# A trial crossbar-transpose DMA of part of X on the sync queue, with its own SBUF buffer and semaphore

A Trainium2 kernel in raw Bass, reviewed for correctness before it was run.

## The reference

~~~python
import numpy as np
import jax
import jax.numpy as jnp
def _softmax(x, axis=-1):
    return jax.nn.softmax(x, axis=axis)
def _gelu(x):
    return jax.nn.gelu(x, approximate=True)
def _silu(x):
    return jax.nn.silu(x)
def _sigmoid(x):
    return jax.nn.sigmoid(x)
def _layernorm(x, axis=-1, eps=1e-05):
    m = jnp.mean(x, axis=axis, keepdims=True)
    v = jnp.var(x, axis=axis, keepdims=True)
    return (x - m) / jnp.sqrt(v + eps)
def _scatter_add(tgt, idx, src, axis=0):
    return tgt.at[idx].add(src)
def _segment_sum(src, seg, n):
    return jax.ops.segment_sum(src, seg, n)
kernel_name = 'mk_macaron_d2_jaxref_r8_ed6a13'
def setup_inputs(seed: int=0):
    np.random.seed(seed)
    _w = jnp.asarray
    def _L0_attn_setup():
        import jax, jax.numpy as jnp
        import numpy as np
        B, S, D = (2, 256, 256)
        H, KVH, DH = (16, 4, 128)
        WIN = 128
        THETA = 10000.0
        def _rotate_half(t):
            half = t.shape[-1] // 2
            return jnp.concatenate([-t[..., half:], t[..., :half]], axis=-1)
        def _rope_tables(seq_len, head_dim, theta, dtype):
            inv_freq = 1.0 / theta ** (jnp.arange(0, head_dim, 2, dtype=jnp.float32) / head_dim)
            freqs = jnp.arange(seq_len, dtype=jnp.float32)[:, None] * inv_freq[None, :]
            cos = jnp.repeat(jnp.cos(freqs), 2, axis=-1).astype(dtype)
            sin = jnp.repeat(jnp.sin(freqs), 2, axis=-1).astype(dtype)
            return (cos[None, :, None, :], sin[None, :, None, :])
        key = jax.random.key(seed)
        ks = jax.random.split(key, 5)
        return {'x': jax.random.normal(ks[0], (B, S, D), dtype=jnp.float32), 'Wq': jax.random.normal(ks[1], (H * DH, D), dtype=jnp.float32) * 0.02, 'Wk': jax.random.normal(ks[2], (KVH * DH, D), dtype=jnp.float32) * 0.02, 'Wv': jax.random.normal(ks[3], (KVH * DH, D), dtype=jnp.float32) * 0.02, 'Wo': jax.random.normal(ks[4], (D, H * DH), dtype=jnp.float32) * 0.02}
    _L0_attn_in = _L0_attn_setup()
    def _L0_ffn_setup():
        import jax, jax.numpy as jnp
        import numpy as np
        HIDDEN = 256
        INTER = 1024
        BATCH, LOCAL_SEQ = (2, 512)
        key = jax.random.key(seed)
        k1, k2, k3 = jax.random.split(key, 3)
        h_shard = jax.random.normal(k1, (BATCH, LOCAL_SEQ, HIDDEN), dtype=jnp.float32)
        w_gate_up = jax.random.normal(k2, (2 * INTER, HIDDEN), dtype=jnp.float32) * 0.02
        w_down = jax.random.normal(k3, (HIDDEN, INTER), dtype=jnp.float32) * 0.02
        return {'h_shard': h_shard, 'w_gate_up': w_gate_up, 'w_down': w_down}
    _L0_ffn_in = _L0_ffn_setup()
    def _L1_attn_setup():
        import jax, jax.numpy as jnp
        import numpy as np
        ROPE_THETA = 10000.0
        def _apply_rope(x, theta=ROPE_THETA):
            L, d_k = (x.shape[-2], x.shape[-1])
            inv_freq = 1.0 / theta ** (jnp.arange(0, d_k, 2, dtype=jnp.float32) / d_k)
            ang = jnp.arange(L, dtype=jnp.float32)[:, None] * inv_freq[None, :]
            ang = jnp.repeat(ang, 2, axis=-1)
            xr = x.reshape(x.shape[:-1] + (d_k // 2, 2))
            rot = jnp.stack((-xr[..., 1], xr[..., 0]), axis=-1).reshape(x.shape)
            return x * jnp.cos(ang) + rot * jnp.sin(ang)
        key = jax.random.key(seed)
        k1, k2, k3 = jax.random.split(key, 3)
        B, L, D = (2, 256, 256)
        std_qkv = np.sqrt(2.0 / (D + 3 * D)).astype(np.float32)
        std_o = np.sqrt(2.0 / (D + D)).astype(np.float32)
        return {'x': jax.random.normal(k1, (B, L, D), dtype=jnp.float32), 'W_qkv': jax.random.normal(k2, (3 * D, D), dtype=jnp.float32) * std_qkv, 'W_o': jax.random.normal(k3, (D, D), dtype=jnp.float32) * std_o}
    _L1_attn_in = _L1_attn_setup()
    def _L1_ffn_setup():
        import jax, jax.numpy as jnp
        import numpy as np
        B, S, H = (2, 128, 256)
        E, K = (8, 2)
        I = 176
        IS = 704
        WSCALE = 0.02
        key = jax.random.key(seed)
        ks = jax.random.split(key, 9)
        f32 = jnp.float32
        return {'hidden_states': jax.random.normal(ks[0], (B, S, H), dtype=f32), 'gate_w': jax.random.normal(ks[1], (E, H), dtype=f32) * WSCALE, 'w_gate': jax.random.normal(ks[2], (E, H, I), dtype=f32) * WSCALE, 'w_up': jax.random.normal(ks[3], (E, H, I), dtype=f32) * WSCALE, 'w_down': jax.random.normal(ks[4], (E, I, H), dtype=f32) * WSCALE, 'sw_gate': jax.random.normal(ks[5], (H, IS), dtype=f32) * WSCALE, 'sw_up': jax.random.normal(ks[6], (H, IS), dtype=f32) * WSCALE, 'sw_down': jax.random.normal(ks[7], (IS, H), dtype=f32) * WSCALE, 'shared_gate_w': jax.random.normal(ks[8], (H, 1), dtype=f32) * WSCALE}
    _L1_ffn_in = _L1_ffn_setup()
    _d = {'L0_attn_x': _L0_attn_in['x'], 'L0_attn_Wq': _L0_attn_in['Wq'], 'L0_attn_Wk': _L0_attn_in['Wk'], 'L0_attn_Wv': _L0_attn_in['Wv'], 'L0_attn_Wo': _L0_attn_in['Wo'], 'L0_ffn_w_gate_up': _L0_ffn_in['w_gate_up'], 'L0_ffn_w_down': _L0_ffn_in['w_down'], 'L1_attn_W_qkv': _L1_attn_in['W_qkv'], 'L1_attn_W_o': _L1_attn_in['W_o'], 'L1_ffn_gate_w': _L1_ffn_in['gate_w'], 'L1_ffn_w_gate': _L1_ffn_in['w_gate'], 'L1_ffn_w_up': _L1_ffn_in['w_up'], 'L1_ffn_w_down': _L1_ffn_in['w_down'], 'L1_ffn_sw_gate': _L1_ffn_in['sw_gate'], 'L1_ffn_sw_up': _L1_ffn_in['sw_up'], 'L1_ffn_sw_down': _L1_ffn_in['sw_down'], 'L1_ffn_shared_gate_w': _L1_ffn_in['shared_gate_w']}
    _x0 = _d['L0_attn_x']
    _d['L0_attn_x'] = jax.random.normal(jax.random.fold_in(jax.random.key(seed), 1), (4, 256, 256), dtype=_x0.dtype)
    del _x0
    return _d
def reference(L0_attn_x, L0_attn_Wq, L0_attn_Wk, L0_attn_Wv, L0_attn_Wo, L0_ffn_w_gate_up, L0_ffn_w_down, L1_attn_W_qkv, L1_attn_W_o, L1_ffn_gate_w, L1_ffn_w_gate, L1_ffn_w_up, L1_ffn_w_down, L1_ffn_sw_gate, L1_ffn_sw_up, L1_ffn_sw_down, L1_ffn_shared_gate_w):
    def _L0_attn_ref(x, Wq, Wk, Wv, Wo):
        import jax, jax.numpy as jnp
        import numpy as np
        B, S, D = (2, 256, 256)
        H, KVH, DH = (16, 4, 128)
        WIN = 128
        THETA = 10000.0
        def _rotate_half(t):
            half = t.shape[-1] // 2
            return jnp.concatenate([-t[..., half:], t[..., :half]], axis=-1)
        def _rope_tables(seq_len, head_dim, theta, dtype):
            inv_freq = 1.0 / theta ** (jnp.arange(0, head_dim, 2, dtype=jnp.float32) / head_dim)
            freqs = jnp.arange(seq_len, dtype=jnp.float32)[:, None] * inv_freq[None, :]
            cos = jnp.repeat(jnp.cos(freqs), 2, axis=-1).astype(dtype)
            sin = jnp.repeat(jnp.sin(freqs), 2, axis=-1).astype(dtype)
            return (cos[None, :, None, :], sin[None, :, None, :])
        b, s, _ = x.shape
        q = (x @ Wq.T).reshape(b, s, H, DH)
        k = (x @ Wk.T).reshape(b, s, KVH, DH)
        v = (x @ Wv.T).reshape(b, s, KVH, DH)
        cos, sin = _rope_tables(s, DH, THETA, x.dtype)
        q = q * cos + _rotate_half(q) * sin
        k = k * cos + _rotate_half(k) * sin
        groups = H // KVH
        k = jnp.repeat(k, groups, axis=2)
        v = jnp.repeat(v, groups, axis=2)
        q = q.transpose(0, 2, 1, 3)
        k = k.transpose(0, 2, 1, 3)
        v = v.transpose(0, 2, 1, 3)
        scale = DH ** (-0.5)
        scores = jnp.einsum('bhqd,bhkd->bhqk', q, k) * scale
        iq = jnp.arange(s)[:, None]
        ik = jnp.arange(s)[None, :]
        mask = iq >= ik - WIN
        scores = jnp.where(mask[None, None, :, :], scores, jnp.float32(-jnp.inf).astype(scores.dtype))
        attn = jax.nn.softmax(scores, axis=-1)
        out = jnp.einsum('bhqk,bhkd->bhqd', attn, v)
        out = out.transpose(0, 2, 1, 3).reshape(b, s, H * DH)
        return out @ Wo.T
    def _L0_ffn_ref(h_shard, w_gate_up, w_down):
        import jax, jax.numpy as jnp
        import numpy as np
        HIDDEN = 256
        INTER = 1024
        BATCH, LOCAL_SEQ = (2, 512)
        batch, local_seq, hidden = h_shard.shape
        gate_up = jnp.einsum('bsh,oh->bso', h_shard, w_gate_up)
        gate, up = jnp.split(gate_up, 2, axis=-1)
        h = jax.nn.silu(gate) * up
        out = jnp.einsum('bsi,hi->bsh', h, w_down)
        return out
    def _L1_attn_ref(x, W_qkv, W_o):
        import jax, jax.numpy as jnp
        import numpy as np
        ROPE_THETA = 10000.0
        def _apply_rope(x, theta=ROPE_THETA):
            L, d_k = (x.shape[-2], x.shape[-1])
            inv_freq = 1.0 / theta ** (jnp.arange(0, d_k, 2, dtype=jnp.float32) / d_k)
            ang = jnp.arange(L, dtype=jnp.float32)[:, None] * inv_freq[None, :]
            ang = jnp.repeat(ang, 2, axis=-1)
            xr = x.reshape(x.shape[:-1] + (d_k // 2, 2))
            rot = jnp.stack((-xr[..., 1], xr[..., 0]), axis=-1).reshape(x.shape)
            return x * jnp.cos(ang) + rot * jnp.sin(ang)
        B, L, D = x.shape
        H = 16
        dh = D // H
        qkv = jnp.einsum('bld,ed->ble', x, W_qkv)
        q, k, v = jnp.split(qkv, 3, axis=-1)
        q = q.reshape(B, L, H, dh).transpose(0, 2, 1, 3)
        k = k.reshape(B, L, H, dh).transpose(0, 2, 1, 3)
        v = v.reshape(B, L, H, dh).transpose(0, 2, 1, 3)
        q = _apply_rope(q)
        k = _apply_rope(k)
        scale = 1.0 / np.sqrt(dh).astype(np.float32)
        att = jnp.einsum('bhqd,bhkd->bhqk', q, k) * scale
        causal = jnp.tril(jnp.ones((L, L), dtype=bool))
        att = jnp.where(causal, att, -jnp.inf)
        p = jax.nn.softmax(att, axis=-1)
        y = jnp.einsum('bhqk,bhkd->bhqd', p, v)
        y = y.transpose(0, 2, 1, 3).reshape(B, L, D)
        return jnp.einsum('bld,ed->ble', y, W_o)
    def _L1_ffn_ref(hidden_states, gate_w, w_gate, w_up, w_down, sw_gate, sw_up, sw_down, shared_gate_w):
        import jax, jax.numpy as jnp
        import numpy as np
        B, S, H = (2, 128, 256)
        E, K = (8, 2)
        I = 176
        IS = 704
        WSCALE = 0.02
        x = hidden_states
        logits = jnp.einsum('bsh,eh->bse', x, gate_w)
        probs = jax.nn.softmax(logits, axis=-1)
        top_w, top_i = jax.lax.top_k(probs, K)
        top_w = top_w / jnp.sum(top_w, axis=-1, keepdims=True)
        onehot = jax.nn.one_hot(top_i, E, dtype=x.dtype)
        combine = jnp.einsum('bsk,bske->bse', top_w, onehot)
        g = jnp.einsum('bsh,ehi->besi', x, w_gate)
        u = jnp.einsum('bsh,ehi->besi', x, w_up)
        h = jax.nn.silu(g) * u
        expert_out = jnp.einsum('besi,eih->besh', h, w_down)
        moe_out = jnp.einsum('besh,bse->bsh', expert_out, combine)
        sh = jax.nn.silu(x @ sw_gate) * (x @ sw_up)
        shared_out = sh @ sw_down
        shared_gate = jax.nn.sigmoid(x @ shared_gate_w)
        return moe_out + shared_out * shared_gate
    x = L0_attn_x
    x = x + 0.5 * _L0_ffn_ref(_layernorm(x, axis=-1), L0_ffn_w_gate_up, L0_ffn_w_down)
    x = x + _L0_attn_ref(_layernorm(x, axis=-1), L0_attn_Wq, L0_attn_Wk, L0_attn_Wv, L0_attn_Wo)
    x = x + 0.5 * _L0_ffn_ref(_layernorm(x, axis=-1), L0_ffn_w_gate_up, L0_ffn_w_down)
    x = x + 0.5 * _L1_ffn_ref(_layernorm(x, axis=-1), L1_ffn_gate_w, L1_ffn_w_gate, L1_ffn_w_up, L1_ffn_w_down, L1_ffn_sw_gate, L1_ffn_sw_up, L1_ffn_sw_down, L1_ffn_shared_gate_w)
    x = x + _L1_attn_ref(_layernorm(x, axis=-1), L1_attn_W_qkv, L1_attn_W_o)
    x = x + 0.5 * _L1_ffn_ref(_layernorm(x, axis=-1), L1_ffn_gate_w, L1_ffn_w_gate, L1_ffn_w_up, L1_ffn_w_down, L1_ffn_sw_gate, L1_ffn_sw_up, L1_ffn_sw_down, L1_ffn_shared_gate_w)
    return x
_drawn_inputs = setup_inputs
def setup_inputs(seed=0):
    import zlib
    import numpy as np
    out = dict(_drawn_inputs(seed))
    spreads = {}
    factors = {'L0_attn_Wq': 8.0,
     'L0_attn_Wk': 8.0,
     'L1_ffn_gate_w': 6.73,
     'L1_ffn_w_gate': 5.908,
     'L1_ffn_w_up': 5.846,
     'L1_ffn_w_down': 5.842,
     'L1_ffn_sw_gate': 4.041,
     'L1_ffn_sw_up': 4.018,
     'L1_ffn_sw_down': 4.016,
     'L1_ffn_shared_gate_w': 8.0}
    for name, (base, spread) in spreads.items():
        noise = np.random.default_rng([zlib.crc32(name.encode()), seed]).standard_normal(out[name].shape)
        drawn = base * np.exp(spread * noise) if base else spread * noise
        out[name] = jnp.asarray(drawn.astype(out[name].dtype))
    for name, factor in factors.items():
        out[name] = (out[name] * factor).astype(out[name].dtype)
    return out
~~~

## The kernel before

This version passed the check below.

Parts that the change does not touch are left out, as marked.

~~~python
import math
from contextlib import ExitStack
import concourse.bass as bass
from concourse import mybir
P = 128
D = 256
KD = D // P
NB = 4
S = 256
TOK = NB * S
TT = TOK // P
HALF = TOK // 2
TPH = HALF // P
UPH = 2
INTER = 1024
JF = INTER // P
E, I_EXP, I_SH = 8, 176, 704
JM = -(-(E * I_EXP + I_SH) // P)
assert (E * I_EXP + I_SH) % P == P // 2
JS = 6
EXP_TILES = E * I_EXP // P
assert EXP_TILES * P == E * I_EXP and EXP_TILES + JS == JM
GATES = E + 1
KH = I_EXP // 2
NBK = 2 * TOK // P + E - 1
ROWS = (E + 1) * TOK
PRE = {2: 2, 3: 3}
ROW = D + 2
G_N, N_N = 2 * 2 * I_EXP, 2 * D
GLU = 3 * D
H0, KV0 = 16, 4
GRP = H0 // KV0
SC0 = P ** -0.5
NS0 = 2 * H0
RU = KV0 + H0
# ... lines 36 to 40 left out
EPS = 1e-5
SX = 2.0 ** 6
SW = 2.0 ** 10
SH = 2.0 ** 5
SQ = 2.0 ** 4
SP = 2.0 ** 10
A_N, B_N, C_N, D_N = GLU + D, 4 * D, GLU, D
F32, F16, BF16, I32 = mybir.dt.float32, mybir.dt.float16, mybir.dt.bfloat16, mybir.dt.int32
ALU = mybir.AluOpType
ACT = mybir.ActivationFunctionType
AX = mybir.AxisListType
PASSES = ((0, 0), (0, 1), (1, 0))
def pieces(size):
    n, found = 0, []
    while n < E * I_EXP:
        run = min(P - n % P, size - n % size)
        found.append((n // P, n % P, run, n // size, n % size))
        n += run
    return found
def macaron(nc, x_in, wa_in, wb_in, wc_in, wd_in, wg_in, rope0_in, rope1_in, mask_in, idf_in,
            tri_in, sel_in, out):
    ds = bass.ds
    ctx = ExitStack()
    with ctx:
        def sb(name, shape, dt):
            return ctx.enter_context(nc.sbuf_tensor(name, shape, dt))
        def sem(name):
            return ctx.enter_context(nc.semaphore(name))
        WA = sb("WA", [P, A_N * (JF + 1)], F32)
        WB = sb("WB", [P, B_N * (JF + 1)], F32)
        WC = sb("WC", [P, C_N * (JS + 1)], F32)
        WE = sb("WE", [P, G_N * (E + 1)], F32)
        WD = WB[:, 0:D_N * 9]
        WA16 = WA[:, 0:A_N * JF].bitcast(F16).rearrange("p (c s n) -> p c s n", c=JF, s=2)
        WB16 = WB[:, 0:B_N * JF].bitcast(F16).rearrange("p (h s n) -> p h s n", h=H0, s=2)
        WC16 = WC[:, 0:C_N * JS].bitcast(F16).rearrange("p (c s n) -> p c s n", c=JS, s=2)
        WE16 = WE[:, 0:G_N * E].bitcast(F16).rearrange("p (e k s n) -> p e k s n", e=E, k=2, s=2)
        WN = WB[:, D_N * 9:D_N * 9 + N_N * (E + 1)]
        WN16 = WN[0:KH, 0:N_N * E].bitcast(F16).rearrange("p (e k s n) -> p e k s n", e=E, k=2, s=2)
        WD16 = WB[:, 0:D_N * 8].bitcast(F16).rearrange("p (c s n) -> p c s n", c=8, s=2)
        WGR = sb("WGR", [P, KD, 16], F32)
        WGS = sb("WGS", [P, 2, KD, 16], F16)
        X = sb("X", [P, TT, D], F32)
        XT = sb("XT", [P, 2, KD, TOK], F16)
        XN = sb("XN", [P, NB, 2, ROW], F32)
        BST = sb("BST", [P, NB, 2, 6], F32)
        MV = sb("MV", [P, NB, 2, 2], F32)
        RSTD = sb("RSTD", [P, NB, 2, 2], F32)
        NHALF = sb("NHALF", [P, 2], F32)
        T1 = sb("T1", [P, 2, HALF], F32)
        T2 = sb("T2", [P, 2, HALF], F32)
        T3 = sb("T3", [P, HALF], F32)
        NK0 = 2 * KV0 * HALF
        KVR = sb("KVR", [P, NK0 + 2 * TT * KV0 * P], F16)
        KT0 = KVR[:, 0:NK0].rearrange("p (s g t) -> p s g t", s=2, g=KV0)
        V0 = KVR[:, NK0:].rearrange("p (s t n) -> p s t n", s=2, t=TT)
        KZ1 = KVR[:, 0:H1 * HALF].rearrange("p (h t) -> p h t", h=H1)
        QT1 = KVR[:, H1 * HALF:].rearrange("p (h t) -> p h t", t=HALF)
        ARENA = sb("ARENA", [P, 3584], F32)
        PR0 = ARENA[:, 0:1024].rearrange("p (a n) -> p a n", a=2)
        PT0 = ARENA[:, 1024:2048].bitcast(F16).rearrange("p (a s n) -> p a s n", a=2, s=2)
        OT0 = ARENA[:, 2048:2560].bitcast(F16).rearrange("p (a s n) -> p a s n", a=2, s=2)
        QT0 = ARENA[:, 2560:3584].bitcast(F16).rearrange("p (a s n) -> p a s n", a=2, s=2)
        HH = ARENA[:, 0:1024].bitcast(F16).rearrange("p (a s n) -> p a s n", a=2, s=2)
        QK1 = ARENA[:, 0:2048].bitcast(F16).rearrange("p (a h n) -> p a h n", a=2, h=2 * H1)
        PR1 = ARENA[:, 0:1536].rearrange("p (a n) -> p a n", a=2)
        PT1 = ARENA[:, 1536:3072].bitcast(F16).rearrange("p (a s n) -> p a s n", a=2, s=2)
        ROUT = sb("ROUT", [P, 1536], F32)
        RC = ROUT[:, 0:512].rearrange("p (a t e f) -> p a t e f", a=2, t=TPH, e=E)
        RL = ROUT[:, 512:576].rearrange("p (t n) -> p t n", t=TPH)
        RE = ROUT[:, 576:832].rearrange("p (a t n) -> p a t n", a=4, t=TPH)
        EQ = ROUT[:, 832:896].rearrange("p (k t e) -> p k t e", k=2, t=TPH)
        EX = ROUT[:, 896:960].rearrange("p (k t e) -> p k t e", k=2, t=TPH)
        SL = ROUT[:, 960:1024].rearrange("p (k t e) -> p k t e", k=2, t=TPH)
        SLB = ROUT[:, 1024:1056].rearrange("p (t e) -> p t e", t=TPH)
        SF = ROUT[:, 1056:1064].rearrange("p (k t) -> p k t", k=2)
        EK = ROUT[:, 1064:1072].rearrange("p (k t) -> p k t", k=2)
        DEN = ROUT[:, 1072:1080].rearrange("p (k t) -> p k t", k=2)
        FULL = ROUT[:, 1088:1152].rearrange("p (e j) -> p e j", e=E)
        NBE, FIRST, ENDS = (ROUT[:, 1152 + 8 * i:1160 + 8 * i] for i in range(3))
        PAST = ROUT[:, 1184:1376].rearrange("p (b e) -> p b e", e=E)
        BLK = ROUT[:, 1376:1424].rearrange("p (a b) -> p a b", a=2)
        BOF = ROUT[:, 1424:1448]
        MSK = sb("MSK", [P, TT, E], F16)
        IDX = sb("IDX", [P, 2, TT], I32)
        TBL = sb("TBL", [P, 2, 24], I32)
        DIX = sb("DIX", [P, 24], I32)
        IDP = sb("IDP", [P, ROWS // P + TT], I32)
        FREE = sb("FREE", [P, ROWS // P], F32)
        WK = sb("WK", [P, 2, TT], F32)
        SG = sb("SG", [P, TT], F32)
        IOT = sb("IOT", [P, 32], I32)
        KB = sb("KB", [P, 32], F32)
        K128 = sb("K128", [P, E], F32)
        K1024 = sb("K1024", [P, E], F32)
        ST = sb("ST", [P, 2, 4, 2], F32)
        MB1 = sb("MB1", [P, 2, 4], BF16)
        R1 = sb("R1", [P, 2, 4], F32)
        VB1 = WA[:, 0:TT * H1 * VC1].bitcast(F16).rearrange("p (s t h n) -> p s t h n", s=2, t=TT, h=H1)
        O1S = WA[:, 2304:2304 + TT * D].rearrange("p (t n) -> p t n", t=TT)
        XB = WA[:, 4352:4352 + 3 * ROW].rearrange("p (i n) -> p i n", i=3)
        YB = WA[:, 5132:5900].rearrange("p (i n) -> p i n", i=3)
        XTB = WA[:, 5900:6412].bitcast(F16).rearrange("p (a s k t) -> p a s k t", a=2, s=2, k=KD)
        HTB = WA[0:KH, 6412:6924].bitcast(F16).rearrange("p (a s k t) -> p a s k t", a=2, s=2, k=2)
        YG = [w[:, 6928:8976].rearrange("p (u t k n) -> p u t k n", u=UPH, t=2, k=2) for w in (WA, WB)]
        XS = [nc.dram_tensor(f"xs_rows{m}", [ROWS, ROW], F32, kind="Internal").ap() for m in range(2)]
        YT = nc.dram_tensor("yt_rows", [2 * ROWS + 2 * TOK, D], F32, kind="Internal").ap()
        ROPE0 = sb("ROPE0", [P, 2, S], F32)
        ROPE1 = sb("ROPE1", [P, 2, 2, DH1], F32)
        MASK = sb("MASK", [P, P], BF16)
        IDH = sb("IDH", [P, P], F16)
        IDB = sb("IDB", [P, P], BF16)
        IDF = sb("IDF", [P, P], F32)
        ZERO = sb("ZERO", [P, P], F16)
        SWT = sb("SWT", [P, 1], F32)
        LNSP = sb("LNSP", [P, 1], F32)
        LNSP2 = sb("LNSP2", [P, 1], F32)
        TRI = sb("TRI", [P, E, E], F32)
        ONES = sb("ONES", [P, 512], F16)
        LOW = sb("LOW", [P, P], F16)
        PS = ctx.enter_context(nc.psum_tensor("PS", [P, 8, 512], F32))
        GATE, UP = (4, 7), 5
        TXB, GUB, THB, YBK = 0, (4, 5), 1, (6, 7)
        QB, OB = 4, 7
        dma_x = [sem(f"dma_x{i}") for i in range(2)]
        dma_a = [sem(f"dma_a{i}") for i in range(5)]
        dma_b = [sem(f"dma_b{i}") for i in range(1)]
        dma_c, dma_g, dma_n, dma_z = (sem(n) for n in ("dma_c", "dma_g", "dma_n", "dma_z"))
        dma_d, dma_out = sem("dma_d"), sem("dma_out")
        dma_id, dma_wg, dma_const = (sem(n) for n in ("dma_id", "dma_wg", "dma_const"))
        dma_mask, narrowed = sem("dma_mask"), sem("narrowed")
        zeroed, table = sem("zeroed"), sem("table")
        w_scaled, w_lo_pool = sem("w_scaled"), sem("w_lo_pool")
        w_hi, w_lo, wg_hi, wg_lo = (sem(n) for n in ("w_hi", "w_lo", "wg_hi", "wg_lo"))
        x_sum, bn_half, bn_done = sem("x_sum"), sem("bn_half"), sem("bn_done")
        var_scaled, rstd_done, xn_done = sem("var_scaled"), sem("rstd_done"), sem("xn_done")
        turned, turned_hi, turned_lo = sem("turned"), sem("turned_hi"), sem("turned_lo")
        gate_done, up_done = sem("gate_done"), sem("up_done")
        tanh_done, gated, up_mul = sem("tanh_done"), sem("gated"), sem("up_mul")
        hid_hi, hid_lo, down_done = sem("hid_hi"), sem("hid_lo"), sem("down_done")
        logits, max_route, route, route_act = sem("logits"), sem("max_route"), sem("route"), sem("route_act")
        route_diff, sel_done, prefixed, slotted = (sem(n) for n in ("route_diff", "sel_done", "prefixed", "slotted"))
        idx_done, table_done, x_part = sem("idx_done"), sem("table_done"), sem("x_part")
        rows_zero, iota_done, base_set = sem("rows_zero"), sem("iota_done"), sem("base_set")
        dix_done = sem("dix_done")
        scattered = [sem(f"scattered{i}") for i in range(2)]
        gathered = [sem(f"gathered{i}") for i in range(NB)]
        xb_in = [sem(f"xb_in{i}") for i in range(3)]
        yb_out = [sem(f"yb_out{i}") for i in range(3)]
        xb_turned, xtb_hi, xtb_lo, gu_done = (sem(n) for n in ("xb_turned", "xtb_hi", "xtb_lo", "gu_done"))
        gu_tanh, gu_gated, he_done, he_turned = (sem(n) for n in ("gu_tanh", "gu_gated", "he_done", "he_turned"))
        htb_hi, htb_lo, ye_done, ye_copied = (sem(n) for n in ("htb_hi", "htb_lo", "ye_done", "ye_copied"))
        rope_in, rope_swap, rope_cos, rope_sin = (sem(n) for n in ("rope_in", "rope_swap", "rope_cos", "rope_sin"))
        rope_sum, rope_hi, rope_lo = sem("rope_sum"), sem("rope_hi"), sem("rope_lo")
        v_in, v_hi, v_lo = sem("v_in"), sem("v_hi"), sem("v_lo")
        scores, max_done, shift_done = sem("scores"), sem("max_done"), sem("shift_done")
        exp_done, recip_done, norm_done = sem("exp_done"), sem("recip_done"), sem("norm_done")
        pt_done, pt_hi, pt_lo = sem("pt_done"), sem("pt_hi"), sem("pt_lo")
        pv_done, ot_hi, ot_lo, proj_done = sem("pv_done"), sem("ot_hi"), sem("ot_lo"), sem("proj_done")
        kz_zero, ones_set = sem("kz_zero"), sem("ones_set")
        qk1_in, v1_in, v1_hi, v1_lo = sem("qk1_in"), sem("v1_in"), sem("v1_hi"), sem("v1_lo")
        rope1_mul, rope1_sum, qk1_hi, qk1_lo = (sem(n) for n in ("rope1_mul", "rope1_sum", "qk1_hi", "qk1_lo"))
        qk1_turned, q1_copied, k1_copied = sem("qk1_turned"), sem("q1_copied"), sem("k1_copied")
        scores1, shift1_done, shifted1 = (sem(n) for n in ("scores1", "shift1_done", "shifted1"))
        exp1_done, pt1_done, pt1_hi, pt1_lo = (sem(n) for n in ("exp1_done", "pt1_done", "pt1_hi", "pt1_lo"))
        pv1_done, recip1_done, o1_done, proj1_done = (sem(n) for n in ("pv1_done", "recip1_done", "o1_done", "proj1_done"))
        block = ctx.enter_context(nc.Block())
        def after(eng, semaphore, count):
            if not isinstance(count, int) or count > 0:
                eng.wait_ge(semaphore, count)
        TILES = [JF, JF, JS, JS]
        STEPS = [0, 2 * JF, 4 * JF, 4 * JF + 2 * JS, 4 * JF + 4 * JS]
        GLU_TURN, GLU_OF = [0, 2, 3, 6], [0, 2, 3, 5]
        Y_SCALE = [0.5 / (SH * SW), 1.0 / (SQ * SW), 0.5 / (SH * SW), 0.5 / (SH * SW), 1.0 / (SQ * SW),
                   0.5 / (SH * SW)]
        TURNS = [(n, h) for n in range(5) for h in range(2)] + [(5, 0), (6, 0), (5, 1), (6, 1)]
        NORMS = [t for t in TURNS if t[0] != 5]
        ROUTED = [(3, 0), (3, 1), (6, 0), (6, 1)]
        def turn_count(n, u):
            return UPH * TURNS.index((n, u // UPH)) + u % UPH
        def norm_count(n, u):
            return UPH * NORMS.index((n, u // UPH)) + u % UPH
        def steps_before(f, hf):
            return STEPS[f] + hf * TILES[f]
        def y_ready(eng, phase, u):
            hf = u // UPH
            if phase in GLU_OF:
                f = GLU_OF.index(phase)
                eng.wait_ge(down_done, steps_before(f, hf) + TILES[f])
            elif phase == 1:
                eng.wait_ge(proj_done, NS0 * hf + NS0 - 1 + u % UPH)
            else:
                eng.wait_ge(proj1_done, u + 1)
        def last_tile(f, j):
            return f >= 2 and isinstance(j, int) and j == JS - 1
        def rows(f, j):
            return slice(0, P // 2 if last_tile(f, j) else P)
        def weights(f):
            return WA16 if f < 2 else WC16
        def y_tiles(u):
            return PS[:, u, :].rearrange("p (t n) -> p t n", t=2)
        def split_a(j):
            return j, WA[:, ds((j + 1) * A_N, A_N)], WA16[:, j, 0, :], WA16[:, j, 1, :], 1
        def split_b(j):
            raw = WB[:, ds((j + 1) * B_N, B_N)].rearrange("p (h n) -> p h n", h=2)
            return JF + j, raw, WB16[:, ds(2 * j, 2), 0, :], WB16[:, ds(2 * j, 2), 1, :], 1
        def split_c(j):
            return ORDER.index(("c", j)), WC[:, ds((j + 1) * C_N, C_N)], WC16[:, j, 0, :], WC16[:, j, 1, :], prior("c", j)
        def split_g(j):
            raw = WE[:, (j + 1) * G_N:(j + 2) * G_N].rearrange("p (m k n) -> p k m n", m=2, k=2)
            hi, lo = (WE16[:, j, :, s, :].rearrange("p k (m n) -> p k m n", m=2) for s in range(2))
            return ORDER.index(("g", j)), raw, hi, lo, prior("g", j)
        def split_n(j):
            raw = WN[0:KH, ds((j + 1) * N_N, N_N)].rearrange("p (k n) -> p k n", k=2)
            return ORDER.index(("n", j)), raw, WN16[:, j, :, 0, :], WN16[:, j, :, 1, :], prior("n", j)
        def split_d(j):
            return ORDER.index(("d", j)), WD[:, ds((j + 1) * D_N, D_N)], WD16[:, j, 0, :], WD16[:, j, 1, :], prior("d", j)
        FIFTH = [("c", j) for j in range(JS)] + [("g", j) for j in range(JF - JS)]
        SIXTH = [("g", j) for j in range(JF - JS, E)]
        N_AT = 4
        ORDER = [("a", j) for j in range(JF)] + [("b", j) for j in range(JF)]
        for step in range(JF):
            ORDER += [FIFTH[step]] + ([("n", step - N_AT)] if step >= N_AT else [])
        for step in range(JF):
            ORDER += SIXTH[step:step + 1] + ([("n", step + JF - N_AT)] if step + JF - N_AT < E else [])
        ORDER += [("d", j) for j in range(8)]
        READY_C, W_ALL = ORDER.index(("d", 0)), len(ORDER)
        def prior(kind, j):
            return ORDER.index((kind, j)) - ORDER.index((kind, j - 1)) if j else 1
        SPLIT_OF = {"c": split_c, "g": split_g, "n": split_n, "d": split_d}
        def share(x, i):
            if len(x.shape) > 2:
                return x[:, i]
            n = x.shape[1] // 2
            return x[:, i * n:(i + 1) * n]
        def wait_split(eng, count):
            eng.wait_ge(w_lo, count)
            eng.wait_ge(w_lo_pool, count)
        def splits(f, hf, j):
            if (f, hf) == (0, 0):
                return [] if isinstance(j, int) and j >= JF - 2 else [split_a(j + 2)]
            if (f, hf) == (0, 1):
                return [split_b(j)]
            if (f, hf) == (1, 0):
                kind, i = FIFTH[j]
                return [SPLIT_OF[kind](i)] + ([split_n(j - N_AT)] if j >= N_AT else [])
            if (f, hf) == (1, 1):
                return [SPLIT_OF[kind](i) for kind, i in SIXTH[j:j + 1]] + \
                    ([split_n(j + JF - N_AT)] if j + JF - N_AT < E else [])
            return []
        HOSTED = {(0, 0): (0, 1), (0, 1): (1, 0), (1, 0): (2, 1), (1, 1): (3, 0), (2, 0): (3, 1),
                  (2, 1): None, (3, 0): (6, 1), (3, 1): None}
        def low_on_pool(f, hf):
            return f >= 2 and hf == 0
        def shared_parts(m):
            return m * (2 * UPH + 2 * 3 + 2 * 5 + 0) + 2 * UPH
        def run_glu(eng, f, hf, step, side, parts=(0, 99)):
            n = TILES[f]
            if f:
                for j in range(max(parts[0], 0), min(parts[1], n)):
                    step(f, hf, j, j % 2)
                    side(f, hf, j)
                return
            for j in range(3):
                step(f, hf, j, j % 2)
                side(f, hf, j)
            pairs = (n - 1) // 2 - ((f, hf) == (0, 0))
            with eng.Fori(1, pairs) as pair:
                for e in range(2):
                    step(f, hf, 2 * pair + 1 + e, 1 - e)
            for j in range(2 * pairs + 1, n):
                step(f, hf, j, j % 2)
        def slot_uses(g):
            return g // 3
        def slot_total(i, m):
            return len([g for g in range(NBK * (m + 1)) if g % 3 == i])
        def lagged(i, x, k, n):
            if isinstance(i, int) and not 0 <= 4 * i + x - k < 4 * n:
                return None
            return (i - 1 if x < k else i), (x - k) % 4
        P0, P1 = H0 // 2, H1 // 4
        N_CONST = 3
        def half_of(q, hf):
            return slice(hf * HALF, (hf + 1) * HALF)
        def odd_bank(hf):
            return 2 * (1 - hf)
        QK1B, TURN1B = 4, 6
        def v_bank(hf, i):
            return 2 * hf + i % 2
        def pt1_part(a, s, i):
            return PT1[:, a, s, i * BLK1 * P:(i + 1) * BLK1 * P]
        def up_bank(f, a):
            return UP + a
        def value_bank(hf, i):
            return 2 * hf + i if i < 2 else 4 + i
        @block.sync
        def _(sp):
            x3 = x_in.rearrange("b (t p) d -> p (b t) d", p=P)
            o3 = out.rearrange("b (t p) d -> p (b t) d", p=P)
            sp.dma_start(X[:, 0:TPH, :], x3[:, 0:TPH, :]).then_inc(dma_x[0], 16)
            sp.dma_start(WA[:, A_N:2 * A_N], wa_in[:, 0:A_N]).then_inc(dma_a[0], 16)
            sp.dma_start(WA[:, 2 * A_N:3 * A_N], wa_in[:, A_N:2 * A_N]).then_inc(dma_a[1], 16)
            sp.dma_start(X[:, TPH:, :], x3[:, TPH:, :]).then_inc(dma_x[1], 16)
            sp.dma_start(WA[:, 3 * A_N:4 * A_N], wa_in[:, 2 * A_N:3 * A_N]).then_inc(dma_a[2], 16)
            sp.dma_start(WA[:, 4 * A_N:5 * A_N], wa_in[:, 3 * A_N:4 * A_N]).then_inc(dma_a[3], 16)
            sp.dma_start(WA[:, 5 * A_N:], wa_in[:, 4 * A_N:]).then_inc(dma_a[4], 16)
            for dst, src in ((ROPE0, rope0_in), (ROPE1, rope1_in), (TRI, tri_in)):
                sp.dma_start(dst.ap(), src).then_inc(dma_const, 16)
            sp.dma_start(WB[:, B_N:], wb_in).then_inc(dma_b[0], 16)
            sp.dma_start(WC[:, C_N:], wc_in[:, EXP_TILES * C_N:]).then_inc(dma_c, 16)
            for c, i0, n, e, at in pieces(I_EXP):
                raw = WE[:, (e + 1) * G_N:(e + 2) * G_N].rearrange("p (j n) -> p j n", j=4)
                side = wc_in[:, c * C_N:c * C_N + 2 * D].rearrange("p (j i) -> p j i", j=4)
                sp.dma_start(raw[:, :, at:at + n], side[:, :, i0:i0 + n]).then_inc(dma_g, 16)
            sp.wait_ge(rows_zero, 1)
            sp.wait_ge(base_set, 5)
            for table in XS:
                t3 = table.rearrange("(a p) d -> p a d", p=P)
                sp.dma_start(t3[:, :, 0:D + 1], ROUT[:, 0:D + 1].rearrange("p (o n) -> p o n", o=1)
                             .broadcast_to([P, ROWS // P, D + 1])).then_inc(dma_z, 16)
                sp.dma_start(t3[:, :, D + 1:ROW], FREE[:, :].rearrange("p (a o) -> p a o", o=1),
                             allow_slow_non_contiguous=True).then_inc(dma_z, 16)
            sp.wait_ge(proj_done, 2 * NS0)
            for c, i0, n, part, at in pieces(KH):
                e, k = part // 2, part % 2
                sp.dma_start(WN[at:at + n, (e + 1) * N_N + k * D:(e + 1) * N_N + (k + 1) * D],
                             wc_in[i0:i0 + n, c * C_N + 2 * D:(c + 1) * C_N]).then_inc(dma_n, 16)
            sp.dma_start(WD[:, D_N:], wd_in).then_inc(dma_d, 16)
            def expert_blocks(m):
                sp.wait_ge(table_done, m + 1)
                for hf in range(2):
                    sp.wait_ge(scattered[hf], 16 * 2 * TPH * (m + 1))
                for b in range(NBK):
                    g = NBK * m + b
                    row = sp.value_load(TBL[0:1, 1, b:b + 1], min_val=0, max_val=ROWS // P - 1)
                    after(sp, xb_turned, g - 2)
                    after(sp, dix_done, g - 2)
                    sp.dma_start(XB[:, g % 3, :], XS[m][ds(row * P, P), :]).then_inc(xb_in[g % 3], 16)
                for i in range(3):
                    sp.wait_ge(yb_out[i], 16 * slot_total(i, m))
                for u in range(NB):
                    sp.dma_start(YG[u // UPH][:, u % UPH], YT[2 * ROWS + 4 * P * u:2 * ROWS + 4 * P * (u + 1), :]
                                 .rearrange("(t p k) d -> p t k d", t=2, k=2)).then_inc(gathered[u], 16)
            expert_blocks(0)
            expert_blocks(1)
            for u in range(NB):
                sp.wait_ge(x_sum, 5 * NB + u + 1)
                sp.dma_start(o3[:, 2 * u:2 * u + 2, :], X[:, 2 * u:2 * u + 2, :]).then_inc(dma_out, 16)
            sp.wait_ge(dma_out, 16 * NB)
        @block.gpsimd
        def _(pool):
            pl = nc.gpsimd
            pl.memset(ZERO[:, :], 0.0).then_inc(zeroed, 1)
            pl.memset(ONES[:, :], 1.0).then_inc(zeroed, 1)
            pl.memset(NHALF[:, :], -0.5).then_inc(zeroed, 1)
            pl.memset(LNSP[:, :], math.log(SP)).then_inc(zeroed, 1)
            pl.memset(SWT[:, :], SW).then_inc(zeroed, 1)
            pool.wait_ge(zeroed, 5)
            def turn(n, hf, units=range(UPH)):
                for u in (UPH * hf + i for i in units):
                    c = norm_count(n, u)
                    pool.wait_ge(bn_done, 2 * c + 2)
                    pl.tensor_scalar(RSTD[:, u, 0, :], MV[:, u, :, 1], SX ** -2, EPS * SX ** -2,
                                     ALU.mult, ALU.add).then_inc(var_scaled, 1)
                    pool.wait_ge(var_scaled, c + 1)
                    pl.tensor_tensor(RSTD[:, u, 1, :], RSTD[:, u, 0, :], NHALF[:, :],
                                     ALU.pow).then_inc(rstd_done, 1)
            def split(c, raw, hi, lo, back):
                r = share(raw, 1)
                pool.wait_ge(w_hi, c + 1)
                by = SWT[0:r.shape[0], :]
                if len(r.shape) == 3:
                    by = by.rearrange("p (m n) -> p m n", m=1)
                pl.tensor_tensor(r, r, by.broadcast_to(list(r.shape)), ALU.mult).then_inc(w_scaled, 1)
                pool.wait_ge(w_scaled, c + 1)
                pl.tensor_tensor(share(lo, 1), r, share(hi, 1), ALU.subtract).then_inc(w_lo_pool, 1)
            def glu_step(f, hf, j, a):
                st = steps_before(f, hf) + j
                for x in splits(f, hf, j):
                    split(*x)
                if low_on_pool(f, hf):
                    pool.wait_ge(hid_hi, st + 1)
                    r = rows(f, j)
                    pl.tensor_tensor(HH[r, a, 1, :], T3[r, :], HH[r, a, 0, :], ALU.subtract).then_inc(hid_lo, 1)
            def glu_side(f, hf, j):
                t = HOSTED[f, hf]
                if t and j < 2:
                    turn(*t, (j,))
                if (f, hf) == (2, 0) and j < TPH:
                    scatter(3, 0, (j,))
            def scatter(n, hf, tiles=range(TPH)):
                m = ROUTED.index((n, hf)) // 2
                pool.wait_ge(dma_z, 64)
                pool.wait_ge(idx_done, ROUTED.index((n, hf)) + 1)
                for t in (TPH * hf + i for i in tiles):
                    for k in range(2):
                        pl.indirect_dma_start(XS[m], bass.IndirectOffsetOnAxis(ap=IDX[:, k, t:t + 1], axis=0),
                                              XN[:, t // 2, t % 2, :], None,
                                              bounds_check=ROWS - 1).then_inc(scattered[hf], 16)
            def results(m, b):
                g = NBK * m + b
                pool.wait_ge(ye_copied, g + 1)
                pool.wait_ge(dix_done, g + 1)
                pl.indirect_dma_start(YT, bass.IndirectOffsetOnAxis(ap=DIX[:, b:b + 1], axis=0), YB[:, g % 3, :], None,
                                      bounds_check=2 * ROWS + 2 * TOK - 1).then_inc(yb_out[g % 3], 16)
            def prepare1(i):
                pool.wait_ge(proj_done, 2 * NS0)
                pool.wait_ge(w_lo_pool, READY_C + (2, 5, 8, 8)[i])
                pool.wait_ge(hid_lo, steps_before(2, 1))
                k6 = KZ1.rearrange("p (h e) t -> p h e t", e=2)
# ... lines 451 to 544 left out
        def _(act):
# ... lines 546 to 674 left out
            def copies1(hf, i, t):
                act.wait_ge(qk1_turned, t + 1)
                q = PS[:, TURN1B, :].bitcast(F16).rearrange("p (h t) -> p h t", t=P)
                k = PS[P // 2:, TURN1B + 1, :].bitcast(F16).rearrange("p (h t) -> p h t", t=P)
                sc.activation(QT1[:, :, ds(i * P, P)], q, ACT.Copy).then_inc(q1_copied, 1)
                act.wait_ge(k1_copied, t + 1)
# ... lines 681 to 799 left out
        def _(dve):
# ... lines 801 to 1133 left out
            def copies1(hf, i, t):
                dve.wait_ge(qk1_turned, t + 1)
                k = PS[0:P // 2, TURN1B + 1, :].bitcast(F16).rearrange("p (h t) -> p h t", t=P)
                v.tensor_copy(KZ1.rearrange("p (h e) t -> p h e t", e=2)[0:P // 2, :, 0, ds(i * P, P)],
                              k).then_inc(k1_copied, 1)
            def step1(hf, p, q):
                g = NG1 * hf + 4 * p + q
                a = q % 2
                if lagged(p, q, 0, P1):
                    dve.wait_ge(scores1, g + 1)
                    bank = 4 if a else 2 * hf
                    for qt, cols in ((0, slice(0, P)), (1, slice(P, 3 * P))):
                        v.tensor_reduce(MB1[:, a, 2 * qt:2 * qt + 2], PS[:, bank:bank + 2, cols], AX.X, ALU.max,
                                        negate=True).then_inc(shift1_done, 1)
                item, turned_item = lagged(p, q, 3, P1), lagged(p, q, 2, P1)
                def low(i):
# ... lines 1150 to 1259 left out
        def _(pe):
            te = nc.tensor
            def product(dst, left, right, first=True, last=True):
                for n, (a, b) in enumerate(PASSES):
                    ins = te.matmul(dst, left(a), right(b), start=first and n == 0, stop=last and n == 2,
                                    skip_group_check=True)
                return ins
            def turn(n, hf):
# ... lines 1268 to 1277 left out
            def clear(hf):
                for u in range(UPH * hf, UPH * hf + UPH):
                    te.matmul(PS[:, u, :], ZERO[:, :], ONES[:, :], start=True, stop=False, skip_group_check=True)
            def route_logits(n, hf):
                pe.wait_ge(turned_lo, turn_count(n, UPH * hf + 1) + 1)
# ... lines 1283 to 1290 left out
            def prefix(n, hf):
# ... lines 1292 to 1294 left out
                mine = MSK[:, TPH * hf:TPH * hf + TPH, :]
                te.matmul(out8[:, 0:TPH * E], LOW[:, :], mine.rearrange("p t e -> p (t e)"), start=True, stop=False,
                          skip_group_check=True)
                for t in range(TPH * hf + TPH):
                    at0 = max(t - TPH * hf + 1, 0)
                    n_out = TPH + 1 - at0
                    ins = te.matmul(out8[:, at0 * E:].rearrange("p (t e) -> p t e", e=E), ONES[:, 0:P],
                                    MSK[:, t:t + 1, :].broadcast_to([P, n_out, E]), start=False,
                                    stop=t == TPH * hf + TPH - 1, skip_group_check=True)
                ins.then_inc(prefixed, 1)
            def down(f, hf, j, a, st):
# ... lines 1306 to 1421 left out
            def step0(hf, p, x):
                st, r = NS0 * hf + 4 * p + x, RU * hf + KV0 + 2 * p
                a = x % 2
                if lagged(p, x, 0, P0):
# ... lines 1426 to 1430 left out
                    for qt in range(2):
                        q0 = a * S + qt * P
                        ins = product(PS[:, bank, qt * S:(qt + 1) * S], lambda s: QT0[:, x // 2, s, q0:q0 + P],
                                      lambda s: KT0[:, s, g, a * S:(a + 1) * S], True, qt == 1)
                        if qt == 0:
                            te.matmul(PS[:, bank, P:S], IDB[:, :], MASK[:, :], start=False, stop=True,
                                      skip_group_check=True)
                    ins.then_inc(scores, 1)
                if lagged(p, x, 2, P0):
# ... lines 1440 to 1520 left out
            def turn_qk(hf, t, a):
                pe.wait_ge(qk1_lo, 2 * t + 2)
                for x in range(H1):
                    src = QK1[:, a, :, :].rearrange("p h n -> p (h n)")[:, x * P:(x + 1) * P]
                    dst = PS[:, TURN1B + x // (H1 // 2), :].bitcast(F16)
                    y = x % (H1 // 2)
                    ins = te.transpose(dst[:, y * P:(y + 1) * P], src, IDH[:, :])
                ins.then_inc(qk1_turned, 1)
            def scores_of(hf, p, q):
                bank = 4 if q % 2 else 2 * hf
                after(pe, exp1_done, NG1 * hf + 4 * p + q - 1)
                for i in range(2):
                    for qt, c0 in ((0, 0), (1, P)):
                        te.matmul(PS[:, bank + i, c0:c0 + (qt + 1) * P],
                                  QT1[:, 2 * p + q // 2, i * S + qt * P:i * S + (qt + 1) * P],
                                  KZ1[:, 4 * p + q, i * S:i * S + (qt + 1) * P], start=qt == 0, stop=False,
                                  skip_group_check=True)
                        ins = te.matmul(PS[:, bank + i, 2 * c0:2 * c0 + P], IDB[:, :], MASK[:, :], start=False,
                                        stop=False, skip_group_check=True)
                ins.then_inc(scores1, 1)
            def step1(hf, p, q):
# ... lines 1542 to 1564 left out
                if lagged(p, q, 0, P1):
                    pe.wait_ge(shift1_done, 2 * g + 2)
                    for i in range(2):
                        for qt, c0 in ((0, 0), (1, P)):
                            n = (qt + 1) * P
                            ins = te.matmul(PS[:, bank + i, c0:c0 + n], IDB[:, :],
                                            MB1[:, a, 2 * qt + i:2 * qt + i + 1].broadcast_to([P, n]),
                                            start=False, stop=qt == 1, skip_group_check=True)
                    ins.then_inc(shifted1, 1)
                if q < 3 and lagged(p, q, 0, P1):
# ... lines 1575 to 1657 left out
            def keep_busy(n):
                for _ in range(n):
                    te.matmul(PS[:, GATE[0], :], ZERO[:, :], ONES[:, :],
                              start=True, stop=True)
            pe.wait_ge(zeroed, 2)
            keep_busy(12)
# ... lines 1664 to 1737 left out
def kernel(**inputs):
# ... lines 1739 to 1745 left out
    for name, a in zip(names, [t["L0_attn_x"]] + _pack(np, t) + _tables(np)):
        a = np.ascontiguousarray(a)
        arrays[name + "_dram"] = a
        args.append(nc.dram_tensor(name + "_dram", a.shape, mybir.dt.from_np(a.dtype), kind="ExternalInput").ap())
    args.append(nc.dram_tensor("out_dram", (NB, S, D), F32, kind="ExternalOutput").ap())
# ... lines 1751 to 1753 left out
~~~

## The change

The change tries the DMA crossbar transpose, SBUF to SBUF, inside the real kernel. Once the first half of `X` has landed, the sync engine reads two token tiles as 16-bit elements and writes eight 128×128 transposed blocks into a scratch buffer, `QTEST`. A dedicated semaphore, `testing`, holds the sync queue until the transpose completes, and the remaining weight loads follow. Nothing consumes `QTEST`, so the computation itself stays as it was.

~~~diff
--- before.py
+++ after.py
@@ -147,8 +147,10 @@
         YT = nc.dram_tensor("yt_rows", [2 * ROWS + 2 * TOK, D], F32, kind="Internal").ap()
         ROPE0 = sb("ROPE0", [P, 2, S], F32)
         ROPE1 = sb("ROPE1", [P, 2, 2, DH1], F32)
         MASK = sb("MASK", [P, P], BF16)
+        QTEST = sb("QTEST", [P, 1024], F16)
+        testing = sem("testing")
         IDH = sb("IDH", [P, P], F16)
         IDB = sb("IDB", [P, P], BF16)
         IDF = sb("IDF", [P, P], F32)
         ZERO = sb("ZERO", [P, P], F16)
@@ -346,8 +348,11 @@
             sp.dma_start(WA[:, 5 * A_N:], wa_in[:, 4 * A_N:]).then_inc(dma_a[4], 16)
             for dst, src in ((ROPE0, rope0_in), (ROPE1, rope1_in), (TRI, tri_in)):
                 sp.dma_start(dst.ap(), src).then_inc(dma_const, 16)
             sp.dma_start(WB[:, B_N:], wb_in).then_inc(dma_b[0], 16)
+            sp.wait_ge(dma_x[0], 16)
+            sp.dma_start(QTEST[:, :].rearrange("p (g t) -> p g t", g=8), X[:, 0:2, :].rearrange("p t d -> p (t d)").bitcast(F16), transpose=True).then_inc(testing, 16)
+            sp.wait_ge(testing, 16)
             sp.dma_start(WC[:, C_N:], wc_in[:, EXP_TILES * C_N:]).then_inc(dma_c, 16)
             for c, i0, n, e, at in pieces(I_EXP):
                 raw = WE[:, (e + 1) * G_N:(e + 2) * G_N].rearrange("p (j n) -> p j n", j=4)
                 side = wc_in[:, c * C_N:c * C_N + 2 * D].rearrange("p (j i) -> p j i", j=4)
~~~

## The check

The check is the build for the chip, then a run in the instruction-level simulator with its race detector on. The run must end, and the outputs must be finite and agree with the reference within bounds. The ways it can end:

A. it passes
B. a data race: two accesses to the same memory (SBUF, PSUM or DRAM) that nothing orders, a PSUM bank conflict among them
C. a semaphore race: a wait that different increments can meet, or an increment or clear that is not ordered with a wait and can change what the wait sees
D. deadlock or hang: instructions wait on each other for ever, whether the build finds the cycle, the simulator stops, or the run times out
E. NaN or inf turns up in an output or on the way
F. wrong values: finite, but they differ from the reference by more than the check allows
G. a read of memory that was never written or still holds another tile's data, or an access out of bounds
H. the build refuses the kernel: no space, an operand or instruction that the hardware rules do not allow, or a check of the builder such as low-precision accumulation
I. the chip stops the program with an error

## The review, before the run

**Source buffer `X[:, 0:2, :]`, the place of least trust.** The load of `X[:, 0:TPH, :]` (tiles 0 to 3) raises `dma_x[0]` by 16. The new `sp.wait_ge(dma_x[0], 16)` therefore orders the transpose's read after that load. The second load writes `X[:, TPH:, :]`, which is disjoint.

The opposite direction is the problem. `X` is the residual stream and is updated in place; the `x_sum` counts and the final store from `X` show this. Tiles 0 and 1 are unit u=0. Their first update is phase 0, gated by `y_ready` on `down_done >= steps_before(0, 0) + TILES[0]`, which is 8. `HOSTED[(0, 1)]` places norm (1, 0) beside GLU (0, 1), so this update comes early.

That write needs to know the transpose has finished reading. `testing` is waited on by SP alone. Another engine can learn of it only through a semaphore raised by something SP issues after `sp.wait_ge(testing, 16)`. Those are `dma_c`, `dma_g`, `dma_z`, `dma_n`, `dma_d`, `xb_in`, `gathered` and `dma_out`.

- GLU (0, 0) splits only `a` tiles, and `dma_a` is issued before the transpose.
- GLU (0, 1) splits only `b` tiles, and `dma_b` is also issued before it.
- `c` tiles enter at (1, 0) through `FIFTH`, after the attention phase. `g` follows those.
- The visible `dma_z` wait is in `scatter`, in the routed phase. `n` and `d` loads wait for `proj_done`.

No visible path runs from the transpose's completion to the phase 0 write of `X[:, 0:2, :]`. Issue order on the SP queue does not help, because `dma_x`, `dma_a` and `dma_b`, which the early phases wait on, are issued before the transpose. In time the transpose very probably ends long before the update, so values would be right. A detector that works by ordering should still report a write after an unordered read. Part of the vector engine's code is not shown, and an early wait on `dma_c` there would close the gap, but the load order argues against one.

**Destination `QTEST`.** It has one writer and no reader, and is not aliased.

**SBUF space.** The listed tensors sum to about 208,100 bytes per partition. `QTEST` adds 1024 × 2 = 2,048, giving about 210,150. The usable limit is about 212,992 (224 KiB less 16 KiB). Padding the few 4-, 8- and 16-byte tensors to 32 adds little over 100 bytes. It fits narrowly.

**Semaphores.** The kernel goes from about 130 to 131 of the 256 on the core, of which some are reserved. `testing` gets one increment of 16 and one wait for 16. No second increment can satisfy that wait.

**Deadlock.** The transpose depends only on `dma_x[0]`. The wait delays `dma_c` and later loads but no producer of the transpose depends on them. Safe.

**Transpose operands.** It is issued on SP, so the hardware path applies. The destination is SBUF, the dtype is 2 bytes and there are 128 partitions. `X[:, 0:2, :]` flattens to 512 fp32, and the bitcast gives [128, 1024]. The output view is [128, 8, 128], with the same element count. A builder that wants exactly reversed 2-D shapes would refuse this. The required 32-byte alignment also depends on the allocator, since `NHALF` (8 bytes) and `MB1` (16 bytes) sit before `QTEST`. Packed without padding, `QTEST` would start at 24 mod 32. This leaves real weight on H.

**Numerics.** The fp16 view of fp32 bits includes low mantissa halves. About 1 in 32 of those has an all-ones fp16 exponent, so some two thousand NaN or inf patterns move through the DMA. They never reach the output. A finite check on DMA data would see them.

**Crossbar exclusivity.** No other DMA transpose or gather with transpose is visible, so two streams cannot mix.

Chances: A 17%, B 46%, C 1%, D 2%, E 10%, F 1%, G 2%, H 20%, I 1%.

Forecast: B.

## The result

The version produced NaN or inf.

~~~text
NonfiniteError: X has 2051 nan elements, 1.564788818359375%
~~~

## The repair

A later version passed the same check. Against the failing version:

~~~diff
--- before.py
+++ after.py
@@ -343,20 +343,20 @@
             sp.dma_start(WA[:, A_N:2 * A_N], wa_in[:, 0:A_N]).then_inc(dma_a[0], 16)
             sp.dma_start(WA[:, 2 * A_N:3 * A_N], wa_in[:, A_N:2 * A_N]).then_inc(dma_a[1], 16)
             sp.dma_start(X[:, TPH:, :], x3[:, TPH:, :]).then_inc(dma_x[1], 16)
             sp.dma_start(WA[:, 3 * A_N:4 * A_N], wa_in[:, 2 * A_N:3 * A_N]).then_inc(dma_a[2], 16)
             sp.dma_start(WA[:, 4 * A_N:5 * A_N], wa_in[:, 3 * A_N:4 * A_N]).then_inc(dma_a[3], 16)
             sp.dma_start(WA[:, 5 * A_N:], wa_in[:, 4 * A_N:]).then_inc(dma_a[4], 16)
             for dst, src in ((ROPE0, rope0_in), (ROPE1, rope1_in), (TRI, tri_in)):
                 sp.dma_start(dst.ap(), src).then_inc(dma_const, 16)
             sp.dma_start(WB[:, B_N:], wb_in).then_inc(dma_b[0], 16)
-            sp.wait_ge(dma_x[0], 16)
-            sp.dma_start(QTEST[:, :].rearrange("p (g t) -> p g t", g=8), X[:, 0:2, :].rearrange("p t d -> p (t d)").bitcast(F16), transpose=True).then_inc(testing, 16)
+            sp.wait_ge(zeroed, 2)
+            sp.dma_start(QTEST[:, 0:512].rearrange("p (g t) -> p g t", g=4), ONES[:, :], transpose=True).then_inc(testing, 16)
             sp.wait_ge(testing, 16)
             sp.dma_start(WC[:, C_N:], wc_in[:, EXP_TILES * C_N:]).then_inc(dma_c, 16)
             for c, i0, n, e, at in pieces(I_EXP):
                 raw = WE[:, (e + 1) * G_N:(e + 2) * G_N].rearrange("p (j n) -> p j n", j=4)
                 side = wc_in[:, c * C_N:c * C_N + 2 * D].rearrange("p (j i) -> p j i", j=4)
                 sp.dma_start(raw[:, :, at:at + n], side[:, :, i0:i0 + n]).then_inc(dma_g, 16)
             sp.wait_ge(rows_zero, 1)
             sp.wait_ge(base_set, 5)
             for table in XS:
~~~

## Why

**The fault.** The new DMA reads fp32 data under a 16-bit float type: `X[:, 0:2, :].rearrange("p t d -> p (t d)").bitcast(F16)`. `X` is declared `[P, TT, D], F32`, so the slice is 128 partitions of 2 × 256 = 512 fp32 words. The bitcast turns it into 128 × 1024 = 131,072 fp16 elements. Each fp32 word supplies two of them: a high half and a low half.

The high half holds the sign, the eight exponent bits and the top seven mantissa bits. Read as fp16, its exponent field is the top five bits of the fp32 exponent. Those are all ones only for enormous values, which a normal draw does not produce.

The low half holds the sixteen low mantissa bits, which are close to random. An fp16 is NaN when its five exponent bits are all ones and its ten mantissa bits are not all zero. That is 2 × 1023 = 2,046 of 65,536 patterns. There are 65,536 low halves, so about 2,046 NaNs are expected, with a spread of about 45.

**The message.** The tool reports `X has 2051 nan elements, 1.564788818359375%`. The ratio 2051 / 131,072 is exactly 1.564788818359375%. So the denominator is the fp16 element count of this operand, and the count is within a fraction of a spread of the estimate. The message names `X`, the DMA's source.

Missing data does not explain it. `sp.wait_ge(dma_x[0], 16)` orders the read after the load of `X[:, 0:TPH, :]`, and unwritten memory would not give about one in 64 of the elements. The fp32 values in `X` are sound; only the type under which this instruction reads them makes NaNs.

**The repair.** The line that removes the fault replaces the source with `ONES[:, :]`. `ONES` is a real F16 tensor `[P, 512]`, set by `pl.memset(ONES[:, :], 1.0)`. Every element is 1.0, so no NaN pattern exists.

`QTEST[:, 0:512]` with `g=4` only fits the smaller source. `sp.wait_ge(zeroed, 2)` replaces the wait on `dma_x[0]` because the source has a different producer. Neither accounts for the NaNs. The `QTEST` and `testing` declarations, `transpose=True` and the wait on `testing` all stay, and that version passed, so they are not the fault.

The repair avoids the case and does not make a split-fp32 transpose acceptable. The trial no longer moves values of `X`. As all its elements are equal, its result also cannot show whether blocks land in the right places. Nothing shown reads `QTEST`, so the model's output does not depend on it either way.

To keep the original trial, the source and destination could be viewed as a 16-bit integer type, which has no NaN. That is not run. The DMA page of the Trainium skill lists bf16 and fp16 alone as dtypes for the transpose on its ucode path, and nothing shown says whether the builder takes an integer type.

**Not settled.** The run very probably stopped at the transpose's read, before the later in-place update of `X[:, 0:2, :]`, so it does not show whether that write is ordered after the DMA's read. The repair stops reading `X`, and so takes away that question too. The message does not say whether fp16 infinities were counted; about two would be expected.

## On a chip

Probably only the checker objects: nothing shown says that a transpose DMA stops on NaN patterns, and the DMA page of the Trainium skill describes it as a reordering of 2-byte data. By the code shown, nothing reads `QTEST`, so those patterns would not reach the output. This is not run on a chip.

## The review in hindsight

The review named the cause but chose another letter. It wrote that "some two thousand NaN or inf patterns move through the DMA" and that "A finite check on DMA data would see them", and gave E only 10%.

What went wrong is the weight. "They never reach the output." is true but does not close the suspicion, since case E also covers a NaN met on the way. The dtype on the DMA's operand, `bitcast(F16)`, makes the patterns visible to a check that reads the operand under that type.

Order of events should also have weighed against B. The review itself said "the transpose very probably ends long before the update". The NaNs are met at the transpose's read, and the suspected race needs the later write. With both faults present, the NaN would very probably have come first. That the detector would report the pair was assumed and remains untested.

The weight on H rested on shape and alignment doubts. The build accepted the `[128, 8, 128]` destination, because the run got as far as data.

## What to carry to other kernels

When a change bitcasts fp32 data to a 16-bit float type to move it, count the bit patterns: random low halves give about one NaN in 32 as fp16 (about one in 256 as bf16), and a check of operands can stop the run even if nobody reads the result. Work out the expected count and denominator, since a matching percentage in the message helps to identify the operand. Trial instructions inside a full kernel face the same checks as the real ones. A source of equal finite values avoids the NaNs but cannot show whether a transpose put elements in the right place.
